# A change to a kernel

A Trainium2 kernel in raw Bass for eight cores. Each change is traced through the code before it is run; then its result is given, and at the end why.

## The inputs

From the reference program:

~~~python
kernel_name = 'mk_recurrent_d2_jaxref_1024_f71ae9'
~~~

The reference program's inputs, by name, type and shape, before any split over the cores:

~~~text
L0_attn_x: float32 [8, 2048, 1024]
L0_attn_Wz: float32 [1024, 1024]
L0_attn_bz: float32 [1024]
L0_attn_Wh: float32 [1024, 1024]
L0_attn_bh: float32 [1024]
L0_ffn_w_gate: int32 [3072, 1024]
L0_ffn_w_up: int32 [3072, 1024]
L0_ffn_w_down: int32 [1024, 3072]
L1_attn_W_qkv: float32 [3072, 1024]
L1_ffn_W_r: float32 [1024, 1024]
L1_ffn_W_k: float32 [1024, 1024]
L1_ffn_W_v: float32 [1024, 1024]
L1_ffn_mu_r: float32 [1024]
L1_ffn_mu_k: float32 [1024]
~~~

## The kernel

This version passes the check below. Parts that the changes do not touch are left out, as marked.

~~~python
import collections
import contextlib
import numpy as np
import ml_dtypes
import concourse.bass as bass
import concourse.mybir as mybir
from concourse.bass_utils import run_bass_kernel_spmd
F32 = mybir.dt.float32
BF16 = mybir.dt.bfloat16
I32 = mybir.dt.int32
AF = mybir.ActivationFunctionType
ALU = mybir.AluOpType
AX = mybir.AxisListType
D, T, H = 1024, 2048, 3072
HT = 1024
SP = 512
NC8, NM, NT = 8, 24, 16
QSCALE = float(D) ** -0.5
FSCALE = 1.0 / (127.0 * 127.0)
EPS_LN = 1e-5
EPS_A = 1e-8
XN = 0
HB = XN + 16384
X1 = HB + 24576
XRK = X1 + 16384
TMP = XRK + 16384
WR = TMP + 8192
ZZ = WR + 8192
ST = ZZ + 10240
SQ = ST + 2048
COLS = SQ + 2048
KACT, WQ, WK = HB, HB + 8192, HB + 16384
PT0, PB = HB, HB + 16384
XRH, XKH = (XRK, X1), (XRK + 8192, X1 + 8192)
WD = ZZ
HS = ZZ + 6144
GG = HS + 2048
MD, ACCX, ACCQ = ST, HS, ST
AQK = ZZ
class Sem:
    def __init__(self, h, name):
        self.h, self.name, self.n = h, name, 0
class Line:
    def __init__(self, eng, sem=None, own=False):
        self.eng, self.sem, self.own, self.seen = eng, sem, own, {}
    def after(self, *toks):
        if self.own:
            toks += ((self.sem, self.sem.n),)
        for t in toks:
            if t is not None and t[1] > self.seen.get(t[0].name, 0):
                self.eng.wait_ge(t[0].h, t[1])
                self.seen[t[0].name] = t[1]
    def did(self, ins):
        ins.then_inc(self.sem.h, 1)
        self.sem.n += 1
        return (self.sem, self.sem.n)
def build_program():
    nc = bass.Bass("TRN2", target_bir_lowering=False)
    te, ve, se = nc.tensor, nc.vector, nc.scalar
    def din(name, shape, dt):
        return nc.dram_tensor(name, shape, dt, kind="ExternalInput").ap()
# ... lines 62 to 65 left out
    cb = din("cb", [128, 32], F32)
# ... lines 67 to 75 left out
    onesd = din("onesd", [128, 128], BF16)
    identd = din("identd", [128, 128], BF16)
    out = nc.dram_tensor("out", [D, T], F32, kind="ExternalOutput").ap()
    x1s = nc.dram_tensor("x1s", [NC8, 128, T], F32, kind="Internal").ap()
    gs = nc.dram_tensor("gs", [NC8, 128, T], BF16, kind="Internal").ap()
    es = contextlib.ExitStack()
    S = es.enter_context(nc.sbuf_tensor("S", [128, COLS], BF16))
    ones = es.enter_context(nc.sbuf_tensor("ones", [128, 128], BF16))
    ident = es.enter_context(nc.sbuf_tensor("ident", [128, 128], BF16))
    CB = es.enter_context(nc.sbuf_tensor("CB", [128, 64], F32))
    BN = es.enter_context(nc.sbuf_tensor("BN", [128, 16 * 12], F32))
    MV = es.enter_context(nc.sbuf_tensor("MV", [128, 64], F32))
    DG = es.enter_context(nc.sbuf_tensor("DG", [128, 256], BF16))
    PS = es.enter_context(nc.psum_tensor("PS", [128, 4096], F32))
    def bf(col, n):
        return S[:, col:col + n]
    def fp(col, n):
        return S[:, col:col + 2 * n].bitcast(F32)
    def sem(name):
        return Sem(es.enter_context(nc.semaphore(name)), name)
    def sems(name, n):
        return [sem(f"{name}{i}") for i in range(n)]
    DGB = DG[:, 0:8]
    PE, DVE, ACT = Line(te, sem("s_pe")), Line(ve, sem("s_dve"), True), Line(se, sem("s_act"), True)
    POOL, SYN = Line(nc.gpsimd, sem("s_pool"), True), Line(nc.sync)
    def dma(line, dst, src, s):
        line.eng.dma_start(dst, src).then_inc(s.h, 16)
        s.n += 16
        return (s, s.n)
    def dma_t(dst, src, s):
        SYN.eng.dma_start_transpose(dst, src).then_inc(s.h, 16)
        s.n += 16
        return (s, s.n)
    bank_free = [None] * 8
    ring = collections.deque(range(8))
    def bank():
        b = ring[0]
        ring.rotate(-1)
        PE.after(bank_free[b])
        return b
    def ps(b, n=512):
        return PS[:, b * 512:b * 512 + n]
    def psb(b):
        return PS[:, b * 512:(b + 1) * 512].bitcast(BF16)
    def mms(dst, pairs):
        n = len(pairs)
        for i, (l, r) in enumerate(pairs):
            ins = te.matmul(dst, l, r, start=(i == 0), stop=(i == n - 1))
        return PE.did(ins)
    def mul(o, a, b):
        return DVE.did(ve.tensor_mul(o, a, b))
    def chunks(ap, c):
        return ap.rearrange("p (c j) -> p c j", c=c)
    wseq = []
    w_sem = sems("s_w", 8)
    w_free = [None] * 8
    w_tok = []
    def w_load():
        k = len(w_tok)
        if k < len(wseq):
            POOL.after(w_free[k % 8])
            w_tok.append(dma(POOL, bf(WR + (k % 8) * 1024, 1024), wseq[k], w_sem[k % 8]))
    def w_done(k, tok):
        w_free[k % 8] = tok
        w_load()
    def w_tile(k, c):
        return S[:, WR + (k % 8) * 1024 + c * 128:WR + (k % 8) * 1024 + (c + 1) * 128]
# ... lines 143 to 155 left out
    def d_load():
        k = len(d_tok)
        if k < 16:
            POOL.after(d_free[k % 2])
            d_tok.append(dma(POOL, bf(WD + (k % 2) * 3072, 3072), wd[k % 8], d_sem[k % 2]))
    with es:
        c_sem, i_sem = sem("s_c"), sem("s_i")
        xk_sem = sems("s_xk", 8)
        NBZ, BH, MUR, MUK, EPS = 32, 8, 16, 24, 40
        def x_tile(i):
            return fp(X1 + (i % 8) * 2048, 1024)
        xk_tok = []
        def xk_load(i):
            xk_tok.append(dma(SYN, x_tile(i), xk[i * 128:(i + 1) * 128, :], xk_sem[i % 8]))
        xk_load(0)
        i_tok = dma(SYN, ident[:], identd, i_sem)
        for i in range(1, 4):
            xk_load(i)
        eps_tok = DVE.did(ve.memset(CB[:, EPS:EPS + 1], EPS_LN))
        POOL.did(nc.gpsimd.memset(MV[:, 56:60], -0.5))
        ACT.after(eps_tok)
        ACT.did(se.activation(CB[:, EPS + 1:EPS + 2], CB[:, EPS:EPS + 1], AF.Silu))
        PE.after(i_tok)
        ln0_tok = {}
        xn_tok = {}
        xnb_free = [None] * 4
        xfree = {}
        nb_tok, tr_tok = {}, {}
        def ln0_stats(i):
            DVE.after(xk_tok[i])
            x = x_tile(i)
            b = BN[:, i * 12:i * 12 + 12]
            DVE.did(ve.bn_stats(b[:, 0:6], x[:, 0:512]))
            t = DVE.did(ve.bn_stats(b[:, 6:12], x[:, 512:1024]))
            DVE.after(t)
            ln0_tok[i] = DVE.did(ve.bn_aggr(MV[:, i * 2:i * 2 + 2], b))
        def ln0_rstd(i, n=1):
            var = MV[:, i * 2:(i + n) * 2].rearrange("p (t k) -> p t k", k=2)[:, :, 1:2]
            rs, half = [MV[:, o:o + n].rearrange("p (t k) -> p t k", k=1) for o in (32 + i, 56)]
            POOL.after(ln0_tok[i + n - 1])
            t = POOL.did(nc.gpsimd.tensor_scalar(rs, var, EPS_LN, None, ALU.add))
            POOL.after(t)
            t = POOL.did(nc.gpsimd.tensor_tensor(rs, rs, half, ALU.pow))
            for q in range(i, i + n):
                ln0_tok[q] = t
            if n == 1:
                POOL.after(t)
                nb_tok[i] = POOL.did(nc.gpsimd.tensor_scalar(MV[:, 48 + i:49 + i], MV[:, i * 2:i * 2 + 1],
                                                             MV[:, 32 + i:33 + i], -1.0, ALU.mult, ALU.mult))
        def ln0_norm(i, act=False):
            xb = bf(XRK + (i % 4) * 1024, 1024)
            mean, rstd, nb = MV[:, i * 2:i * 2 + 1], MV[:, 32 + i:33 + i], MV[:, 48 + i:49 + i]
            if act:
                ACT.after(nb_tok[i], xnb_free[i % 4])
                t = ACT.did(se.activation(xb, x_tile(i), AF.Identity, scale=rstd, bias=nb))
            else:
                DVE.after(ln0_tok[i], xnb_free[i % 4])
                t = DVE.did(ve.tensor_scalar(xb, x_tile(i), mean, rstd, ALU.subtract, ALU.mult))
            ln0_tok[i] = t
            xfree[i] = t
        def ln0_transpose(i, dve=False, copy=True):
            xb = bf(XRK + (i % 4) * 1024, 1024)
            PE.after(ln0_tok[i])
            b = bank()
            for c in range(NC8):
                ins = te.transpose(psb(b)[:, c * 128:(c + 1) * 128], xb[:, c * 128:(c + 1) * 128], ident[:])
            t = PE.did(ins)
            xnb_free[i % 4] = t
            tr_tok[i] = (b, t)
            if copy:
                ln0_copy(i, dve)
        def ln0_copy(i, dve=False):
            b, t = tr_tok[i]
            h, off = i // 8, (i % 8) * 128
            dst = chunks(bf(XN + h * 8192, 8192), 8)[:, :, off:off + 128]
            if dve:
                DVE.after(t)
                t = DVE.did(ve.tensor_copy(dst, chunks(psb(b), 8)))
            else:
                ACT.after(t)
                t = ACT.did(se.activation(dst, chunks(psb(b), 8), AF.Identity))
            bank_free[b] = t
            xn_tok[i] = t
        def w_pair():
            w_load()
            w_load()
        def keep_warm(n):
            for _ in range(n):
                te.matmul(PS[:, 7 * 512:7 * 512 + 128], ident[:], ident[:], start=True, stop=True)
        ln0_stats(0)
        ln0_rstd(0)
        POOL.after(xk_tok[1])
        w_pair()
        ln0_norm(0, True)
        ln0_transpose(0)
        keep_warm(16)
        ln0_stats(1)
        ln0_rstd(1)
        SYN.after(ln0_tok[1])
        xk_load(4)
        xk_load(5)
        w_pair()
        ln0_norm(1, True)
        ln0_transpose(1, True, False)
        keep_warm(8)
        ln0_stats(2)
        ln0_rstd(2)
        SYN.after(ln0_tok[2])
        xk_load(6)
        xk_load(7)
        c_tok = dma(SYN, CB[:, 0:32], cb, c_sem)
        c_tok = dma(SYN, ones[:], onesd, c_sem)
        ln0_norm(2, True)
        ln0_transpose(2)
        ln0_stats(3)
        ln0_rstd(3)
        w_pair()
        ln0_copy(1, True)
        ln0_norm(3)
        ln0_transpose(3, True)
        keep_warm(10)
        ln0_stats(4)
        ln0_rstd(4)
        ln0_norm(4, True)
        ln0_stats(5)
        ln0_rstd(5)
        w_pair()
        def span1_a():
            ln0_norm(5, True)
            ln0_stats(6)
            ln0_rstd(6)
        def span1_b():
            ln0_transpose(5)
            ln0_norm(6, True)
            ln0_stats(7)
            ln0_rstd(7)
        early0 = [span1_a, span1_b, lambda: ln0_norm(7), lambda: None]
        early0_mid = [None, lambda: ln0_transpose(4), lambda: ln0_transpose(6), lambda: ln0_transpose(7, True)]
        late0 = collections.deque()
        for i in range(8, NT, 4):
            late0.append(lambda i=i: [ln0_stats(q) for q in range(i, i + 4)])
            late0.append(lambda i=i: (ln0_rstd(i, 4), [ln0_norm(q) for q in range(i, i + 4)]))
            late0.append(lambda: None)
            late0.append(lambda i=i: [ln0_transpose(q) for q in range(i, i + 2)])
            late0.append(lambda i=i: [ln0_transpose(q) for q in range(i + 2, i + 4)])
        hs_free = collections.deque([None] * 4)
        hs_slot = collections.deque(range(4))
        h_tok = {}
        def xn_span(h, c, s):
            return S[:, XN + h * 8192 + c * 1024 + s * 512:XN + h * 8192 + c * 1024 + (s + 1) * 512]
        def gate_up(h, m, s, k, mid=None):
            PE.after(w_tok[k])
            bg = bank()
            mm = mms(ps(bg), [(w_tile(k, c), xn_span(h, c, s)) for c in range(NC8)])
            q = hs_slot[0]
            hs_slot.rotate(-1)
            sil = bf(HS + q * 512, 512)
            ACT.after(mm, hs_free.popleft())
            at = ACT.did(se.activation(sil, ps(bg), AF.Silu, scale=1.0 / 127.0))
            bank_free[bg] = at
            if mid:
                mid()
            PE.after(w_tok[k + 1])
            bu = bank()
            mm = mms(ps(bu), [(w_tile(k + 1, c), xn_span(h, c, s)) for c in range(NC8)])
            DVE.after(mm, at)
            vt = mul(bf(HB + m * 1024 + s * 512, 512), sil, ps(bu))
            bank_free[bu] = vt
            hs_free.append(vt)
            h_tok[m, s] = vt
            return mm
        x1_sem = sems("s_x1", 8)
        xs_sem = sems("s_xs", 8)
        x_tok, xs_tok, x1_tok = {}, {}, {}
        g_free = [None, None]
        mix_free = [None, None]
        scan_tok = {}
        CAR = 48
        def x_load(h, e):
            x_tok[h, e] = dma(SYN, fp(X1 + e * 2048, 1024), xt[e * 128:(e + 1) * 128, h * HT:(h + 1) * HT], x1_sem[e])
        acc_tok = {}
        sq_free = [None]
        HILO = [TMP + i * 1024 for i in range(4)]
        def stat_chunk(h, e):
            accx, accq, sq = fp(ACCX, 1024), fp(ACCQ, 1024), fp(SQ, 1024)
            xe = fp(X1 + e * 2048, 1024)
            ACT.after(x1_tok[h, e], sq_free[0])
            if e == 0:
                DVE.after()
                ACT.after((DVE.sem, DVE.sem.n))
                acc_tok[h] = ACT.did(se.activation(accq, xe, AF.Square))
                return
            t = ACT.did(se.activation(sq, xe, AF.Square))
            DVE.after()
            DVE.did(ve.tensor_add(accx, fp(X1, 1024) if e == 1 else accx, xe))
            DVE.after(t, acc_tok[h])
            sq_free[0] = acc_tok[h] = DVE.did(ve.tensor_add(accq, accq, sq))
            if e < 6:
                return
            for i, a in enumerate((accx, accq)):
                DVE.after(mix_free[0])
                t = DVE.did(ve.tensor_copy(bf(HILO[2 * i], 1024), a))
                DVE.after(t)
                acc_tok[h] = DVE.did(ve.tensor_sub(bf(HILO[2 * i + 1], 1024), a, bf(HILO[2 * i], 1024)))
        def down_mix(h, e, kd, k):
            gslot = GG + (e % 2) * 1024
            PE.after(d_tok[kd])
            gt = None
            for s in range(2):
                b = bank()
                if e == 0:
                    PE.after(h_tok[NM - 1, s])
                mm = mms(ps(b), [(S[:, WD + (kd % 2) * 3072 + m * 128:WD + (kd % 2) * 3072 + (m + 1) * 128],
                                  bf(HB + m * 1024 + s * 512, 512)) for m in range(NM)])
                ACT.after(mm, g_free[e % 2])
                gt = ACT.did(se.activation(bf(gslot + s * 512, 512), ps(b), AF.Silu, scale=FSCALE))
                bank_free[b] = gt
            d_free[kd % 2] = mm
            d_load()
            if e:
                stat_chunk(h, e - 1)
            av = fp(TMP + (e % 2) * 4096, 1024)
            zv = fp(TMP + (e % 2) * 4096 + 2048, 1024)
            PE.after(w_tok[k], w_tok[k + 1])
            for s in range(2):
                c0 = slice(s * 512, (s + 1) * 512)
                b = bank()
                mm = mms(ps(b), [(w_tile(k, c), xn_span(h, c, s)) for c in range(NC8)])
                ACT.after(mm, mix_free[e % 2])
                at = ACT.did(se.activation(av[:, c0], ps(b), AF.Tanh, scale=0.5, bias=CB[:, NBZ + e:NBZ + e + 1]))
                bank_free[b] = at
                b = bank()
                mm = mms(ps(b), [(w_tile(k + 1, c), xn_span(h, c, s)) for c in range(NC8)])
                DVE.after(at)
                zt = DVE.did(ve.tensor_scalar(zv[:, c0], av[:, c0], 0.5, 0.5, ALU.mult, ALU.add))
                DVE.after(zt, mm)
                bt = DVE.did(ve.scalar_tensor_tensor(zv[:, c0], ps(b), CB[:, BH + e:BH + e + 1], zv[:, c0],
                                                     ALU.add, ALU.mult))
                bank_free[b] = bt
            w_done(k, mm)
            w_done(k + 1, mm)
            t = DVE.did(ve.tensor_scalar(av, av, -0.5, 0.5 + EPS_A, ALU.mult, ALU.add))
            DVE.after(t, bt, scan_tok.get(e))
            init = 0.0 if h == 0 else CB[:, CAR + e:CAR + e + 1]
            t = DVE.did(ve.tensor_tensor_scan(zv, av, zv, init, ALU.mult, ALU.add))
            DVE.after(t)
            if h == 0:
                scan_tok[e] = DVE.did(ve.tensor_copy(CB[:, CAR + e:CAR + e + 1], zv[:, 1023:1024]))
            DVE.after(gt)
            t = mul(zv, zv, bf(gslot, 1024))
            g_free[e % 2] = t
            DVE.after(t, x_tok[h, e])
            x1v = fp(X1 + e * 2048, 1024)
            t = DVE.did(ve.tensor_add(x1v, zv, x1v))
            mix_free[e % 2] = t
            x1_tok[h, e] = t
            SYN.after(t)
            xs_tok[h, e] = dma(SYN, x1s[e, :, h * HT:(h + 1) * HT], x1v, xs_sem[e])
            return mm
        xn1_tok = {}
        xrk_tok = {}
        def ln1_steps(h, xn_ready):
            XR, XK = XRH[h], XKH[h]
            st = {}
            xb, sq = bf(SQ, 1024), bf(SQ + 1024, 1024)
            stats = [(fp(ST, 512), fp(ST + 1024, 512)), (fp(SQ, 512), fp(SQ + 1024, 512))]
            def cast():
                xe = fp(X1 + 7 * 2048, 1024)
                DVE.after(x1_tok[h, 7], acc_tok[h])
                st["xb"] = DVE.did(ve.tensor_copy(xb, xe))
                ACT.after(x1_tok[h, 7], sq_free[0])
                st["sq"] = ACT.did(se.activation(sq, xe, AF.Square))
            def sums():
                for s in range(2):
                    c = slice(s * 512, (s + 1) * 512)
                    hl = [bf(o, 1024)[:, c] for o in HILO]
                    PE.after(acc_tok[h], st["xb"])
                    b = bank()
                    st["mx", s] = (b, mms(ps(b), [(ones[:], r) for r in (hl[0], hl[1], xb[:, c])]))
                    PE.after(st["sq"])
                    b = bank()
                    st["mq", s] = (b, mms(ps(b), [(ones[:], r) for r in (hl[2], hl[3], sq[:, c])]))
            def stat():
                tok = [None, None]
                for s in range(2):
                    mub, rstd = stats[s]
                    (bx, mx), (bq, mq) = st["mx", s], st["mq", s]
                    DVE.after(mx, st["mq", 1][1])
                    t = DVE.did(ve.tensor_scalar(mub, ps(bx), 1.0 / D, None, ALU.mult))
                    bank_free[bx] = t
                    DVE.after(t)
                    t = mul(rstd, mub, mub)
                    DVE.after(t, mq)
                    tok[s] = DVE.did(ve.scalar_tensor_tensor(rstd, ps(bq), 1.0 / D, rstd, ALU.mult, ALU.subtract))
                    bank_free[bq] = tok[s]
                for f, kw in ((AF.Ln, dict(bias=CB[:, EPS:EPS + 1])), (AF.Exp, dict(scale=-0.5))):
                    for s in range(2):
                        ACT.after(tok[s])
                        tok[s] = ACT.did(se.activation(stats[s][1], stats[s][1], f, **kw))
                st["rstd"] = tok
            def affine(q, s):
                mub, rstd = stats[s]
                xq = chunks(fp(X1 + q * 8192, 4096), 4)[:, :, s * 512:(s + 1) * 512]
                tq = chunks(fp(TMP + q * 4096, 2048), 4)
                mb = bass.broadcast_tensor_aps(xq, mub.rearrange("p (c j) -> p c j", c=1))[1]
                rb = bass.broadcast_tensor_aps(xq, rstd.rearrange("p (c j) -> p c j", c=1))[1]
                dst = chunks(bf(XN + h * 8192 + q * 4096, 4096), 4)[:, :, s * 512:(s + 1) * 512]
                DVE.after(st["mq", 1][1])
                t = DVE.did(ve.tensor_sub(tq, xq, mb))
                DVE.after(t, st["rstd"][s], xn_ready)
                xn1_tok[h, s] = mul(dst, tq, rb)
            steps = [lambda: None, cast, lambda: (sums(), stat())]
            for s in range(2):
                for q in range(2):
                    steps.append(lambda q=q, s=s: affine(q, s))
            def edge():
                xf = chunks(bf(XN + h * 8192, 8192), 8)[:, :, 0:1]
                DVE.after(xn1_tok[h, 0], xn1_tok[h, 1])
                if h == 1:
# ... lines 475 to 505 left out
        def step(queue, n=1):
            for _ in range(n):
                if queue:
                    queue.popleft()()
        pe_tok = None
        late1 = None
        for h in range(2):
# ... lines 513 to 515 left out
            for n, (m, s) in enumerate(order):
                k = wpos + 2 * m
                if m == 0:
                    for i in range(8 * h + 4 * s, 8 * h + 4 * s + 4):
                        PE.after(xn_tok[i])
                first = h == 0 and n < 8
                mm = gate_up(h, m, s, k, early0_mid[n] if first and n < 4 else None)
                if first and n < 4:
                    early0[n]()
                if first and n == 3:
                    SYN.after(w_tok[7])
                    for i in range(8, NT):
                        SYN.after(xfree[i - 8])
                        xk_load(i)
# ... lines 530 to 562 left out
        RS, TS, GO = GG, HS, ZZ
# ... lines 564 to 566 left out
        g_tok = {}
# ... lines 568 to 570 left out
        def more_loads():
            nonlocal wvt_tok, fold_tok
            for c in range(NC8):
                fold_tok = dma(POOL, bf(WQ + c * 1024, 1024), wqn[c], f_sem)
                yield
                fold_tok = dma(POOL, bf(WK + c * 1024, 1024), wkn[c], f_sem)
                yield
            POOL.after(xn1_tok[1, 1])
            for c in range(NC8):
                wvt_tok = dma(POOL, bf(TMP + c * 1024, 1024), wvt[c], wvt_sem)
                yield
        def ps2(b):
            return PS[:, b * 512:(b + 2) * 512]
        def both_spans(k, col):
            bs = []
            for s in range(2):
                b = bank()
                mm = mms(ps(b), [(w_tile(k, c), S[:, col + c * 1024 + s * 512:col + c * 1024 + (s + 1) * 512])
                                 for c in range(NC8)])
                bs.append(b)
            assert bs[1] == bs[0] + 1
            return bs, mm
        more = more_loads()
        for h in range(2):
            XR, XK = XRH[h], XKH[h]
# ... lines 596 to 612 left out
            for o in range(NC8):
# ... lines 614 to 631 left out
                SYN.after(t_free)
                go_tok[o % 2] = g_tok[o, h] = dma(SYN, gs[o, :, h * HT:(h + 1) * HT], gv, go_sem[o % 2])
                if h == 0:
                    step(late1, 2 if o in (1, 3) else 1)
                next(more, None)
            wpos += 2 * NC8
            rk_pe = mm
        PE.after(fold_tok)
        aq_tok = None
        for c in range(NC8):
            for hf in range(2):
                b = bank()
                mm = mms(ps(b), [(S[:, WQ + e * 1024 + c * 128:WQ + e * 1024 + (c + 1) * 128],
                                  S[:, WK + e * 1024 + hf * 512:WK + e * 1024 + (hf + 1) * 512]) for e in range(NC8)])
                ACT.after(mm, t_free, *go_tok)
                aq_tok = ACT.did(se.activation(bf(AQK + c * 1024 + hf * 512, 512), ps(b), AF.Identity))
                bank_free[b] = aq_tok
        fold_pe = mm
        VV, YY = X1, XRK
        v_tok = {}
        y_tok = {}
        def xn_tile(tt, c):
            col = XN + (tt // 8) * 8192 + c * 1024 + (tt % 8) * 128
            return S[:, col:col + 128]
        def v_unit(tt, hf):
            PE.after(wvt_tok)
            b = bank()
            mm = mms(ps(b), [(xn_tile(tt, c), S[:, TMP + c * 1024 + hf * 512:TMP + c * 1024 + (hf + 1) * 512])
                             for c in range(NC8)])
            DVE.after(mm, *[xs_tok[1, e] for e in range(NC8)])
            v_tok[tt, hf] = DVE.did(ve.tensor_copy(bf(VV + tt * 1024 + hf * 512, 512), ps(b)))
            bank_free[b] = v_tok[tt, hf]
        def y_unit(e, q):
            PE.after(aq_tok)
            b = bank()
            mm = mms(ps(b), [(S[:, AQK + c * 1024 + e * 128:AQK + c * 1024 + (e + 1) * 128], xn_span(q // 2, c, q % 2))
                             for c in range(NC8)])
            DVE.after(mm)
            y_tok[e, q] = DVE.did(ve.tensor_copy(bf(YY + e * 2048 + q * 512, 512), ps(b)))
            bank_free[b] = y_tok[e, q]
        vq = collections.deque((tt, hf) for tt in range(NT) for hf in range(2))
        for e in range(NC8):
            y_unit(e, 0)
        for _ in range(8):
            v_unit(*vq.popleft())
        ring = collections.deque([4, 5, 6, 7])
        s_free = list(bank_free[0:4])
        pt_sem = sems("s_pt", 4)
        pb_free = [None] * 4
        pt_tok = {}
        pt_free = [None, None]
        XC, GC, RB = WR, WR + 4096, WR + 6144
        OUTC = [ZZ + 8192, ZZ + 9216, ST, ST + 1024]
        xc_sem, gc_sem, o_sem = sems("s_xc", 4), sems("s_gc", 4), sems("s_o", 4)
        xc_tok, gc_tok, o_tok = {}, {}, {}
        fin_free = [None] * 4
        rb_tok = {}
        rbuf_free = [None, None]
        dg_free = [None]
        def fin_load(n):
            q, dc = n // 8, n % 8
            SYN.after(fin_free[n % 4], rk_pe, xs_tok[0, dc], xs_tok[1, dc], g_tok[dc, q // 2])
            xc_tok[n] = dma(SYN, fp(XC + (n % 4) * 1024, 512), x1s[dc, :, q * 512:(q + 1) * 512], xc_sem[n % 4])
            gc_tok[n] = dma(SYN, bf(GC + (n % 4) * 512, 512), gs[dc, :, q * 512:(q + 1) * 512], gc_sem[n % 4])
        for n in range(4):
            fin_load(n)
        def mx(j, i):
            return CB[:, 56 + (j % 2) * 4 + i:57 + (j % 2) * 4 + i]
        exp_tok = {}
        def scores(j):
            for e in range(NC8):
                PE.after(y_tok[e, j // 4])
            PE.after(*s_free)
            t = []
            for sp in range(4):
                mm = mms(ps(sp), [(S[:, YY + c * 2048 + j * 128:YY + c * 2048 + (j + 1) * 128],
                                   xn_span(sp // 2, c, sp % 2)) for c in range(NC8)])
                if sp % 2:
                    DVE.after(mm, exp_tok.get(j - 2))
                    t.append(DVE.did(ve.reduce_max(mx(j, sp // 2), PS[:, (sp - 1) * 512:(sp + 1) * 512], axis=AX.X)))
            DVE.after(*t)
            t = DVE.did(ve.tensor_scalar(mx(j, 2), mx(j, 0), mx(j, 1), -QSCALE, ALU.max, ALU.mult))
            ACT.after(t, pb_free[j % 4], fold_pe)
            exp_tok[j] = ACT.did(se.activation(bf(PB + (j % 4) * 2048, 2048), PS[:, 0:2048], AF.Exp, scale=QSCALE,
                                               bias=mx(j, 2), accum_out=mx(j, 3)))
            s_free[:] = [exp_tok[j]]
        def p_transpose(j):
            q, i = j // 4, j % 4
            dst = chunks(bf(PT0 + (q % 2) * 8192, 8192), 16)[:, :, i * 128:(i + 1) * 128]
            SYN.after(exp_tok[j], pt_free[q % 2], fold_pe)
            pt_tok[j] = pb_free[j % 4] = dma_t(dst, bf(PB + (j % 4) * 2048, 2048), pt_sem[j % 4])
        dg_tok = {}
        def recip(j):
            q, i = j // 4, j % 4
            DVE.after(exp_tok[j])
            rc = CB[:, 42 + (j % 4):43 + (j % 4)]
            t = DVE.did(ve.reciprocal(rc, mx(j, 3)))
            DVE.after(t, dg_free[0])
            t = DVE.did(ve.tensor_scalar(DG[:, 0:128], ident[:], rc, None, ALU.mult))
            DVE.after(t)
            dg_tok[j] = DVE.did(ve.scalar_tensor_tensor(DG[:, 128:256], ident[:], rc, DG[:, 0:128],
                                                        ALU.mult, ALU.subtract))
        def spread(j):
            q, i = j // 4, j % 4
            b = bank()
            PE.after(dg_tok[j])
            te.matmul(PS[:, b * 512:b * 512 + 128], ones[:], DG[:, 0:128], start=True, stop=False)
            mm = PE.did(te.matmul(PS[:, b * 512:b * 512 + 128], ones[:], DG[:, 128:256], start=False, stop=True))
            dg_free[0] = mm
            DVE.after(mm, rbuf_free[q % 2])
            rb_tok[q] = DVE.did(ve.tensor_copy(fp(RB + (q % 2) * 1024 + i * 256, 128), PS[:, b * 512:b * 512 + 128]))
            bank_free[b] = rb_tok[q]
        def av_mms(q, dc, lo=0, hi=512):
            for tt in range(NT):
                PE.after(v_tok[tt, dc // 4])
            for j in range(4 * q, 4 * q + 4):
                PE.after(pt_tok[j])
            b = bank()
            mm = mms(ps(b, hi - lo), [(S[:, VV + tt * 1024 + dc * 128:VV + tt * 1024 + (dc + 1) * 128],
                                       S[:, PT0 + (q % 2) * 8192 + tt * 512 + lo:PT0 + (q % 2) * 8192 + tt * 512 + hi])
                                      for tt in range(NT)])
            pt_free[q % 2] = mm
            return b, mm
        def av_scale(q, dc):
            n = q * 8 + dc
            DVE.after(rb_tok[q], gc_tok[n], o_tok.get(n - 4))
            rbuf_free[q % 2] = mul(fp(OUTC[n % 4], 512), fp(RB + (q % 2) * 1024, 512), bf(GC + (n % 4) * 512, 512))
        def av_out(q, dc, b, mm, lo=0, hi=512):
            n = q * 8 + dc
            ov = fp(OUTC[n % 4], 512)[:, lo:hi]
            DVE.after(mm, xc_tok[n])
            t = mul(ov, ps(b, hi - lo), ov)
            bank_free[b] = t
            DVE.after(t)
            t = DVE.did(ve.tensor_add(ov, ov, fp(XC + (n % 4) * 1024, 512)[:, lo:hi]))
            fin_free[n % 4] = t
            SYN.after(t)
            o_tok[n] = dma(SYN, out[dc * 128:(dc + 1) * 128, q * 512 + lo:q * 512 + hi], ov, o_sem[n % 4])
            if n + 4 < 32:
                fin_load(n + 4)
        def av_unit(q, dc):
            b, mm = av_mms(q, dc)
            av_scale(q, dc)
            av_out(q, dc, b, mm)
        late = collections.deque()
        for j in range(NT):
            q, i = j // 4, j % 4
            scores(j)
            if i:
                p_transpose(j)
            if j:
                spread(j - 1)
            if q < 3:
                y_unit(2 * i, q + 1)
                y_unit(2 * i + 1, q + 1)
            if q == 0:
                late.extend(lambda u=vq.popleft(): v_unit(*u) for _ in range(6))
            else:
                late.extend([lambda q=q, d=2 * i: av_unit(q - 1, d), lambda q=q, d=2 * i + 1: av_unit(q - 1, d)])
            while len(late) > 2:
                late.popleft()()
            if not i:
                p_transpose(j)
            recip(j)
        while late:
            late.popleft()()
        bank_free[0:4] = s_free * 4
        ring.extend([0, 1, 2, 3])
        first = av_mms(3, 0)
        spread(NT - 1)
        av_scale(3, 0)
        av_out(3, 0, *first)
        for dc in range(1, 7):
            av_unit(3, dc)
        two = [(av_mms(3, 7, lo, lo + 256), lo) for lo in (0, 256)]
        av_scale(3, 7)
        for u, lo in two:
            av_out(3, 7, *u, lo, lo + 256)
        SYN.after(*[o_tok[n] for n in range(28, 32)])
    return nc
def pack_w(W, nM, nK):
    W = np.asarray(W)
    W4 = W.reshape(nM, 128, nK, 128)
    return np.ascontiguousarray(W4.transpose(0, 3, 2, 1)).reshape(nM, 128, nK * 128)
def cols(v):
    return np.asarray(v, np.float32).reshape(NC8, 128).T
# ... lines 818 to 839 left out
def kernel(L0_attn_x, L0_attn_Wz, L0_attn_bz, L0_attn_Wh, L0_attn_bh,
# ... lines 841 to 843 left out
    B = x.shape[0]
# ... lines 845 to 860 left out
~~~

## The check

Each version is built for the chip and then run in the instruction-level simulator with its race detector on. The run must end, and the outputs must be finite and agree with the reference within bounds. A version can fail by a data race, a semaphore race, a deadlock, NaN or inf, wrong values, a read of memory that it has not written, or a refusal by the build. The simulator fills memory that was never written with NaN and refuses most reads of bytes that still belong to an earlier tile. The race detector takes semaphore waits and drains, with what follows from them, as order. Queue order serves between TensorE's matmuls and transposes, except in the row-tile case below; on another engine it does not order a compute instruction's write after an earlier compute instruction's read, whatever the distance. It also counts as data races, when nothing orders them, two engines on one PSUM bank and 32-partition quadrant, reads included; two matmuls from different row tiles of one tiling mode into one bank and quadrant; and two Pool instructions in which different Q7 cores both read or both write the same 16 partitions, the cores being counted from each operand's start partition. A wait on an engine's compute instruction covers its earlier compute instructions. Most reads of SBUF or PSUM bytes last written under another tensor's name are refused, padding included.

## Change 1, to the kernel above

~~~diff
--- before.py
+++ after.py
@@ -30,7 +30,7 @@
 SQ = ST + 2048
 COLS = SQ + 2048
 KACT, WQ, WK = HB, HB + 8192, HB + 16384
-PT0, PB = HB, HB + 16384
+PT, PB = (HB, HB + 8192, TMP), HB + 16384
 XRH, XKH = (XRK, X1), (XRK + 8192, X1 + 8192)
 WD = ZZ
 HS = ZZ + 6144
@@ -85,7 +85,7 @@
     CB = es.enter_context(nc.sbuf_tensor("CB", [128, 64], F32))
     BN = es.enter_context(nc.sbuf_tensor("BN", [128, 16 * 12], F32))
     MV = es.enter_context(nc.sbuf_tensor("MV", [128, 64], F32))
-    DG = es.enter_context(nc.sbuf_tensor("DG", [128, 256], BF16))
+    DG = es.enter_context(nc.sbuf_tensor("DG", [128, 8], BF16))
     PS = es.enter_context(nc.psum_tensor("PS", [128, 4096], F32))
     def bf(col, n):
         return S[:, col:col + n]
@@ -165,12 +165,17 @@
         def x_tile(i):
             return fp(X1 + (i % 8) * 2048, 1024)
         xk_tok = []
+        def w_pair():
+            w_load()
+            w_load()
         def xk_load(i):
             xk_tok.append(dma(SYN, x_tile(i), xk[i * 128:(i + 1) * 128, :], xk_sem[i % 8]))
         xk_load(0)
         i_tok = dma(SYN, ident[:], identd, i_sem)
-        for i in range(1, 4):
+        for i in range(1, 8):
             xk_load(i)
+        c_tok = dma(SYN, CB[:, 0:32], cb, c_sem)
+        c_tok = dma(SYN, ones[:], onesd, c_sem)
         eps_tok = DVE.did(ve.memset(CB[:, EPS:EPS + 1], EPS_LN))
         POOL.did(nc.gpsimd.memset(MV[:, 56:60], -0.5))
         ACT.after(eps_tok)
@@ -180,7 +185,7 @@
         xn_tok = {}
         xnb_free = [None] * 4
         xfree = {}
-        nb_tok, tr_tok = {}, {}
+        nb_tok, tr_tok, both_tok = {}, {}, {}
         def ln0_stats(i):
             DVE.after(xk_tok[i])
             x = x_tile(i)
@@ -189,19 +194,28 @@
             t = DVE.did(ve.bn_stats(b[:, 6:12], x[:, 512:1024]))
             DVE.after(t)
             ln0_tok[i] = DVE.did(ve.bn_aggr(MV[:, i * 2:i * 2 + 2], b))
+        def ln0_stats_act(i):
+            x, m = x_tile(i), MV[:, 60:61]
+            junk = bf(XRK + (i % 4) * 1024, 1024)
+            ACT.after(xk_tok[i])
+            t = ACT.did(se.activation(junk, x, AF.Identity, scale=-1.0 / (32 * D), accum_out=m))
+            ACT.after(t)
+            ln0_tok[i] = ACT.did(se.activation(junk, x, AF.Square, scale=1.0 / 32, bias=m,
+                                               accum_out=MV[:, i * 2 + 1:i * 2 + 2]))
         def ln0_rstd(i, n=1):
             var = MV[:, i * 2:(i + n) * 2].rearrange("p (t k) -> p t k", k=2)[:, :, 1:2]
             rs, half = [MV[:, o:o + n].rearrange("p (t k) -> p t k", k=1) for o in (32 + i, 56)]
-            POOL.after(ln0_tok[i + n - 1])
+            POOL.after(*[ln0_tok[q] for q in range(i, i + n)])
             t = POOL.did(nc.gpsimd.tensor_scalar(rs, var, EPS_LN, None, ALU.add))
             POOL.after(t)
             t = POOL.did(nc.gpsimd.tensor_tensor(rs, rs, half, ALU.pow))
             for q in range(i, i + n):
                 ln0_tok[q] = t
-            if n == 1:
-                POOL.after(t)
-                nb_tok[i] = POOL.did(nc.gpsimd.tensor_scalar(MV[:, 48 + i:49 + i], MV[:, i * 2:i * 2 + 1],
-                                                             MV[:, 32 + i:33 + i], -1.0, ALU.mult, ALU.mult))
+        def ln0_bias(i, act=False):
+            m, f = (MV[:, 60:61], 32.0) if act else (MV[:, i * 2:i * 2 + 1], -1.0)
+            POOL.after(ln0_tok[i])
+            nb_tok[i] = POOL.did(nc.gpsimd.tensor_scalar(MV[:, 48 + i:49 + i], m, MV[:, 32 + i:33 + i], f,
+                                                         ALU.mult, ALU.mult))
         def ln0_norm(i, act=False):
             xb = bf(XRK + (i % 4) * 1024, 1024)
             mean, rstd, nb = MV[:, i * 2:i * 2 + 1], MV[:, 32 + i:33 + i], MV[:, 48 + i:49 + i]
@@ -236,54 +250,62 @@
                 t = ACT.did(se.activation(dst, chunks(psb(b), 8), AF.Identity))
             bank_free[b] = t
             xn_tok[i] = t
-        def w_pair():
-            w_load()
-            w_load()
+        def ln0_copy_both(i):
+            b, t = tr_tok[i]
+            h, off = i // 8, (i % 8) * 128
+            dst = chunks(bf(XN + h * 8192, 8192), 8)[:, :, off:off + 128]
+            src = chunks(psb(b), 8)
+            DVE.after(t)
+            tv = DVE.did(ve.tensor_copy(dst[:, 0:4, :], src[:, 0:4, :]))
+            ACT.after(t)
+            ta = ACT.did(se.activation(dst[:, 4:8, :], src[:, 4:8, :], AF.Identity))
+            both_tok[i] = tv
+            bank_free[b] = xn_tok[i] = ta
         def keep_warm(n):
             for _ in range(n):
                 te.matmul(PS[:, 7 * 512:7 * 512 + 128], ident[:], ident[:], start=True, stop=True)
         ln0_stats(0)
         ln0_rstd(0)
+        ln0_bias(0)
         POOL.after(xk_tok[1])
         w_pair()
         ln0_norm(0, True)
-        ln0_transpose(0)
-        keep_warm(16)
+        ln0_transpose(0, True, False)
+        keep_warm(24)
         ln0_stats(1)
         ln0_rstd(1)
-        SYN.after(ln0_tok[1])
-        xk_load(4)
-        xk_load(5)
+        ln0_bias(1)
         w_pair()
+        ln0_stats_act(2)
         ln0_norm(1, True)
         ln0_transpose(1, True, False)
-        keep_warm(8)
-        ln0_stats(2)
-        ln0_rstd(2)
-        SYN.after(ln0_tok[2])
-        xk_load(6)
-        xk_load(7)
-        c_tok = dma(SYN, CB[:, 0:32], cb, c_sem)
-        c_tok = dma(SYN, ones[:], onesd, c_sem)
+        keep_warm(4)
+        ln0_stats(3)
+        ln0_copy(0, True)
+        ln0_rstd(2, 2)
+        ln0_bias(2, True)
+        w_pair()
         ln0_norm(2, True)
-        ln0_transpose(2)
-        ln0_stats(3)
-        ln0_rstd(3)
-        w_pair()
+        ln0_norm(3)
+        ln0_transpose(3, True, False)
         ln0_copy(1, True)
-        ln0_norm(3)
-        ln0_transpose(3, True)
+        ln0_copy(3, True)
+        ln0_transpose(2, True, False)
+        ln0_copy_both(2)
         keep_warm(10)
         ln0_stats(4)
         ln0_rstd(4)
+        ln0_bias(4)
         ln0_norm(4, True)
         ln0_stats(5)
         ln0_rstd(5)
+        ln0_bias(5)
         w_pair()
         def span1_a():
             ln0_norm(5, True)
             ln0_stats(6)
             ln0_rstd(6)
+            ln0_bias(6)
         def span1_b():
             ln0_transpose(5)
             ln0_norm(6, True)
@@ -291,13 +313,15 @@
             ln0_rstd(7)
         early0 = [span1_a, span1_b, lambda: ln0_norm(7), lambda: None]
         early0_mid = [None, lambda: ln0_transpose(4), lambda: ln0_transpose(6), lambda: ln0_transpose(7, True)]
+        x_sem = sems("s_xt", 4)
+        def ln0_dma(i):
+            SYN.after(ln0_tok[i])
+            dst = chunks(bf(XN + 8192, 8192), 8)[:, :, (i % 8) * 128:(i % 8 + 1) * 128]
+            xn_tok[i] = xnb_free[i % 4] = dma_t(dst, bf(XRK + (i % 4) * 1024, 1024), x_sem[i % 4])
         late0 = collections.deque()
-        for i in range(8, NT, 4):
-            late0.append(lambda i=i: [ln0_stats(q) for q in range(i, i + 4)])
-            late0.append(lambda i=i: (ln0_rstd(i, 4), [ln0_norm(q) for q in range(i, i + 4)]))
-            late0.append(lambda: None)
-            late0.append(lambda i=i: [ln0_transpose(q) for q in range(i, i + 2)])
-            late0.append(lambda i=i: [ln0_transpose(q) for q in range(i + 2, i + 4)])
+        for i in range(8, NT):
+            late0.append(lambda i=i: (ln0_stats(i), ln0_rstd(i)))
+            late0.append(lambda i=i: (ln0_norm(i), ln0_dma(i)))
         hs_free = collections.deque([None] * 4)
         hs_slot = collections.deque(range(4))
         h_tok = {}
@@ -333,9 +357,9 @@
         CAR = 48
         def x_load(h, e):
             x_tok[h, e] = dma(SYN, fp(X1 + e * 2048, 1024), xt[e * 128:(e + 1) * 128, h * HT:(h + 1) * HT], x1_sem[e])
-        acc_tok = {}
+        acc_tok, hl_tok = {}, {}
         sq_free = [None]
-        HILO = [TMP + i * 1024 for i in range(4)]
+        HILO = [TMP + 4096 + i * 1024 for i in range(4)]
         def stat_chunk(h, e):
             accx, accq, sq = fp(ACCX, 1024), fp(ACCQ, 1024), fp(SQ, 1024)
             xe = fp(X1 + e * 2048, 1024)
@@ -347,16 +371,25 @@
                 return
             t = ACT.did(se.activation(sq, xe, AF.Square))
             DVE.after()
-            DVE.did(ve.tensor_add(accx, fp(X1, 1024) if e == 1 else accx, xe))
+            src = fp(X1, 1024) if e == 1 else fp(TMP, 1024) if e == 7 else accx
+            accx = fp(TMP, 1024) if e >= 6 else accx
+            if e == 6:
+                DVE.after(mix_free[0])
+            ta = DVE.did(ve.tensor_add(accx, src, xe))
+            if e == 7:
+                DVE.after(ta)
+                hilo(0, accx)
             DVE.after(t, acc_tok[h])
             sq_free[0] = acc_tok[h] = DVE.did(ve.tensor_add(accq, accq, sq))
-            if e < 6:
-                return
-            for i, a in enumerate((accx, accq)):
-                DVE.after(mix_free[0])
-                t = DVE.did(ve.tensor_copy(bf(HILO[2 * i], 1024), a))
-                DVE.after(t)
-                acc_tok[h] = DVE.did(ve.tensor_sub(bf(HILO[2 * i + 1], 1024), a, bf(HILO[2 * i], 1024)))
+            if e == 7:
+                DVE.after(acc_tok[h])
+                acc_tok[h] = hilo(1, accq)
+        def hilo(i, a):
+            DVE.after(mix_free[1])
+            t = DVE.did(ve.tensor_copy(bf(HILO[2 * i], 1024), a))
+            DVE.after(t)
+            hl_tok[i] = DVE.did(ve.tensor_sub(bf(HILO[2 * i + 1], 1024), a, bf(HILO[2 * i], 1024)))
+            return hl_tok[i]
         def down_mix(h, e, kd, k):
             gslot = GG + (e % 2) * 1024
             PE.after(d_tok[kd])
@@ -417,24 +450,14 @@
         def ln1_steps(h, xn_ready):
             XR, XK = XRH[h], XKH[h]
             st = {}
-            xb, sq = bf(SQ, 1024), bf(SQ + 1024, 1024)
             stats = [(fp(ST, 512), fp(ST + 1024, 512)), (fp(SQ, 512), fp(SQ + 1024, 512))]
-            def cast():
-                xe = fp(X1 + 7 * 2048, 1024)
-                DVE.after(x1_tok[h, 7], acc_tok[h])
-                st["xb"] = DVE.did(ve.tensor_copy(xb, xe))
-                ACT.after(x1_tok[h, 7], sq_free[0])
-                st["sq"] = ACT.did(se.activation(sq, xe, AF.Square))
             def sums():
-                for s in range(2):
-                    c = slice(s * 512, (s + 1) * 512)
-                    hl = [bf(o, 1024)[:, c] for o in HILO]
-                    PE.after(acc_tok[h], st["xb"])
-                    b = bank()
-                    st["mx", s] = (b, mms(ps(b), [(ones[:], r) for r in (hl[0], hl[1], xb[:, c])]))
-                    PE.after(st["sq"])
-                    b = bank()
-                    st["mq", s] = (b, mms(ps(b), [(ones[:], r) for r in (hl[2], hl[3], sq[:, c])]))
+                for i, key in enumerate(("mx", "mq")):
+                    PE.after(hl_tok[i])
+                    for s in range(2):
+                        b = bank()
+                        st[key, s] = (b, mms(ps(b), [(ones[:], bf(HILO[2 * i + k], 1024)[:, s * 512:(s + 1) * 512])
+                                                     for k in range(2)]))
             def stat():
                 tok = [None, None]
                 for s in range(2):
@@ -464,7 +487,7 @@
                 t = DVE.did(ve.tensor_sub(tq, xq, mb))
                 DVE.after(t, st["rstd"][s], xn_ready)
                 xn1_tok[h, s] = mul(dst, tq, rb)
-            steps = [lambda: None, cast, lambda: (sums(), stat())]
+            steps = [lambda: None, lambda: stat_chunk(h, 7), lambda: None, lambda: (sums(), stat())]
             for s in range(2):
                 for q in range(2):
                     steps.append(lambda q=q, s=s: affine(q, s))
@@ -517,7 +540,7 @@
                 k = wpos + 2 * m
                 if m == 0:
                     for i in range(8 * h + 4 * s, 8 * h + 4 * s + 4):
-                        PE.after(xn_tok[i])
+                        PE.after(xn_tok[i], both_tok.get(i))
                 first = h == 0 and n < 8
                 mm = gate_up(h, m, s, k, early0_mid[n] if first and n < 4 else None)
                 if first and n < 4:
@@ -637,17 +660,18 @@
             wpos += 2 * NC8
             rk_pe = mm
         PE.after(fold_tok)
-        aq_tok = None
-        for c in range(NC8):
-            for hf in range(2):
+        aq_tok = {}
+        for hf in range(2):
+            for c in range(NC8):
                 b = bank()
                 mm = mms(ps(b), [(S[:, WQ + e * 1024 + c * 128:WQ + e * 1024 + (c + 1) * 128],
                                   S[:, WK + e * 1024 + hf * 512:WK + e * 1024 + (hf + 1) * 512]) for e in range(NC8)])
                 ACT.after(mm, t_free, *go_tok)
-                aq_tok = ACT.did(se.activation(bf(AQK + c * 1024 + hf * 512, 512), ps(b), AF.Identity))
-                bank_free[b] = aq_tok
+                aq_tok[hf] = ACT.did(se.activation(bf(AQK + c * 1024 + hf * 512, 512), ps(b), AF.Identity))
+                bank_free[b] = aq_tok[hf]
         fold_pe = mm
         VV, YY = X1, XRK
+        pt_free = [None] * 3
         v_tok = {}
         y_tok = {}
         def xn_tile(tt, c):
@@ -659,10 +683,11 @@
             mm = mms(ps(b), [(xn_tile(tt, c), S[:, TMP + c * 1024 + hf * 512:TMP + c * 1024 + (hf + 1) * 512])
                              for c in range(NC8)])
             DVE.after(mm, *[xs_tok[1, e] for e in range(NC8)])
+            pt_free[2] = mm
             v_tok[tt, hf] = DVE.did(ve.tensor_copy(bf(VV + tt * 1024 + hf * 512, 512), ps(b)))
             bank_free[b] = v_tok[tt, hf]
         def y_unit(e, q):
-            PE.after(aq_tok)
+            PE.after(aq_tok[e // 4])
             b = bank()
             mm = mms(ps(b), [(S[:, AQK + c * 1024 + e * 128:AQK + c * 1024 + (e + 1) * 128], xn_span(q // 2, c, q % 2))
                              for c in range(NC8)])
@@ -672,27 +697,25 @@
         vq = collections.deque((tt, hf) for tt in range(NT) for hf in range(2))
         for e in range(NC8):
             y_unit(e, 0)
-        for _ in range(8):
+        while ring[0] != 4:
+            ring.rotate(-1)
+        for _ in range(4):
             v_unit(*vq.popleft())
         ring = collections.deque([4, 5, 6, 7])
         s_free = list(bank_free[0:4])
         pt_sem = sems("s_pt", 4)
         pb_free = [None] * 4
         pt_tok = {}
-        pt_free = [None, None]
-        XC, GC, RB = WR, WR + 4096, WR + 6144
+        XC, GC = WR, WR + 4096
         OUTC = [ZZ + 8192, ZZ + 9216, ST, ST + 1024]
         xc_sem, gc_sem, o_sem = sems("s_xc", 4), sems("s_gc", 4), sems("s_o", 4)
         xc_tok, gc_tok, o_tok = {}, {}, {}
         fin_free = [None] * 4
-        rb_tok = {}
-        rbuf_free = [None, None]
-        dg_free = [None]
         def fin_load(n):
             q, dc = n // 8, n % 8
-            SYN.after(fin_free[n % 4], rk_pe, xs_tok[0, dc], xs_tok[1, dc], g_tok[dc, q // 2])
-            xc_tok[n] = dma(SYN, fp(XC + (n % 4) * 1024, 512), x1s[dc, :, q * 512:(q + 1) * 512], xc_sem[n % 4])
-            gc_tok[n] = dma(SYN, bf(GC + (n % 4) * 512, 512), gs[dc, :, q * 512:(q + 1) * 512], gc_sem[n % 4])
+            POOL.after(fin_free[n % 4], rk_pe, xs_tok[0, dc], xs_tok[1, dc], g_tok[dc, q // 2])
+            xc_tok[n] = dma(POOL, fp(XC + (n % 4) * 1024, 512), x1s[dc, :, q * 512:(q + 1) * 512], xc_sem[n % 4])
+            gc_tok[n] = dma(POOL, bf(GC + (n % 4) * 512, 512), gs[dc, :, q * 512:(q + 1) * 512], gc_sem[n % 4])
         for n in range(4):
             fin_load(n)
         def mx(j, i):
@@ -712,35 +735,21 @@
             DVE.after(*t)
             t = DVE.did(ve.tensor_scalar(mx(j, 2), mx(j, 0), mx(j, 1), -QSCALE, ALU.max, ALU.mult))
             ACT.after(t, pb_free[j % 4], fold_pe)
-            exp_tok[j] = ACT.did(se.activation(bf(PB + (j % 4) * 2048, 2048), PS[:, 0:2048], AF.Exp, scale=QSCALE,
-                                               bias=mx(j, 2), accum_out=mx(j, 3)))
+            pb = bf(PB + (j % 4) * 2048, 2048)
+            lg, nb = [CB[:, 42 + (j % 2) * 2 + i:43 + (j % 2) * 2 + i] for i in range(2)]
+            t = ACT.did(se.activation(pb, PS[:, 0:2048], AF.Exp, scale=QSCALE, bias=mx(j, 2), accum_out=mx(j, 3)))
+            ACT.after(t)
+            t = ACT.did(se.activation(lg, mx(j, 3), AF.Ln))
+            ACT.after(t)
+            t = ACT.did(se.activation(nb, lg, AF.Identity, scale=-1.0, bias=mx(j, 2)))
+            ACT.after(t)
+            exp_tok[j] = ACT.did(se.activation(pb, PS[:, 0:2048], AF.Exp, scale=QSCALE, bias=nb))
             s_free[:] = [exp_tok[j]]
         def p_transpose(j):
             q, i = j // 4, j % 4
-            dst = chunks(bf(PT0 + (q % 2) * 8192, 8192), 16)[:, :, i * 128:(i + 1) * 128]
-            SYN.after(exp_tok[j], pt_free[q % 2], fold_pe)
+            dst = chunks(bf(PT[q % 3], 8192), 16)[:, :, i * 128:(i + 1) * 128]
+            SYN.after(exp_tok[j], pt_free[q % 3], fold_pe)
             pt_tok[j] = pb_free[j % 4] = dma_t(dst, bf(PB + (j % 4) * 2048, 2048), pt_sem[j % 4])
-        dg_tok = {}
-        def recip(j):
-            q, i = j // 4, j % 4
-            DVE.after(exp_tok[j])
-            rc = CB[:, 42 + (j % 4):43 + (j % 4)]
-            t = DVE.did(ve.reciprocal(rc, mx(j, 3)))
-            DVE.after(t, dg_free[0])
-            t = DVE.did(ve.tensor_scalar(DG[:, 0:128], ident[:], rc, None, ALU.mult))
-            DVE.after(t)
-            dg_tok[j] = DVE.did(ve.scalar_tensor_tensor(DG[:, 128:256], ident[:], rc, DG[:, 0:128],
-                                                        ALU.mult, ALU.subtract))
-        def spread(j):
-            q, i = j // 4, j % 4
-            b = bank()
-            PE.after(dg_tok[j])
-            te.matmul(PS[:, b * 512:b * 512 + 128], ones[:], DG[:, 0:128], start=True, stop=False)
-            mm = PE.did(te.matmul(PS[:, b * 512:b * 512 + 128], ones[:], DG[:, 128:256], start=False, stop=True))
-            dg_free[0] = mm
-            DVE.after(mm, rbuf_free[q % 2])
-            rb_tok[q] = DVE.did(ve.tensor_copy(fp(RB + (q % 2) * 1024 + i * 256, 128), PS[:, b * 512:b * 512 + 128]))
-            bank_free[b] = rb_tok[q]
         def av_mms(q, dc, lo=0, hi=512):
             for tt in range(NT):
                 PE.after(v_tok[tt, dc // 4])
@@ -748,19 +757,15 @@
                 PE.after(pt_tok[j])
             b = bank()
             mm = mms(ps(b, hi - lo), [(S[:, VV + tt * 1024 + dc * 128:VV + tt * 1024 + (dc + 1) * 128],
-                                       S[:, PT0 + (q % 2) * 8192 + tt * 512 + lo:PT0 + (q % 2) * 8192 + tt * 512 + hi])
+                                       S[:, PT[q % 3] + tt * 512 + lo:PT[q % 3] + tt * 512 + hi])
                                       for tt in range(NT)])
-            pt_free[q % 2] = mm
+            pt_free[q % 3] = mm
             return b, mm
-        def av_scale(q, dc):
-            n = q * 8 + dc
-            DVE.after(rb_tok[q], gc_tok[n], o_tok.get(n - 4))
-            rbuf_free[q % 2] = mul(fp(OUTC[n % 4], 512), fp(RB + (q % 2) * 1024, 512), bf(GC + (n % 4) * 512, 512))
         def av_out(q, dc, b, mm, lo=0, hi=512):
             n = q * 8 + dc
             ov = fp(OUTC[n % 4], 512)[:, lo:hi]
-            DVE.after(mm, xc_tok[n])
-            t = mul(ov, ps(b, hi - lo), ov)
+            DVE.after(mm, xc_tok[n], gc_tok[n], o_tok.get(n - 4))
+            t = mul(ov, ps(b, hi - lo), bf(GC + (n % 4) * 512, 512)[:, lo:hi])
             bank_free[b] = t
             DVE.after(t)
             t = DVE.did(ve.tensor_add(ov, ov, fp(XC + (n % 4) * 1024, 512)[:, lo:hi]))
@@ -771,40 +776,26 @@
                 fin_load(n + 4)
         def av_unit(q, dc):
             b, mm = av_mms(q, dc)
-            av_scale(q, dc)
             av_out(q, dc, b, mm)
-        late = collections.deque()
+        late = collections.deque(lambda u=vq.popleft(): v_unit(*u) for _ in range(7))
         for j in range(NT):
             q, i = j // 4, j % 4
             scores(j)
-            if i:
-                p_transpose(j)
-            if j:
-                spread(j - 1)
+            p_transpose(j)
             if q < 3:
                 y_unit(2 * i, q + 1)
                 y_unit(2 * i + 1, q + 1)
             if q == 0:
-                late.extend(lambda u=vq.popleft(): v_unit(*u) for _ in range(6))
+                late.extend(lambda u=vq.popleft(): v_unit(*u) for _ in range((6, 5, 5, 5)[i]))
             else:
                 late.extend([lambda q=q, d=2 * i: av_unit(q - 1, d), lambda q=q, d=2 * i + 1: av_unit(q - 1, d)])
-            while len(late) > 2:
+            while len(late) > (7 if q < 3 else (6, 5, 4, 0)[i]):
                 late.popleft()()
-            if not i:
-                p_transpose(j)
-            recip(j)
-        while late:
-            late.popleft()()
         bank_free[0:4] = s_free * 4
         ring.extend([0, 1, 2, 3])
-        first = av_mms(3, 0)
-        spread(NT - 1)
-        av_scale(3, 0)
-        av_out(3, 0, *first)
-        for dc in range(1, 7):
+        for dc in range(7):
             av_unit(3, dc)
         two = [(av_mms(3, 7, lo, lo + 256), lo) for lo in (0, 256)]
-        av_scale(3, 7)
         for u, lo in two:
             av_out(3, 7, *u, lo, lo + 256)
         SYN.after(*[o_tok[n] for n in range(28, 32)])
~~~

### Trace

1. Hunks, in order.
- `PT` becomes three buffers (HB, HB+8192, TMP). `DG` shrinks to [128, 8].
- All eight `xk_load` calls and the `cb`/`ones` loads move to the front; `w_pair` moves up.
- New `ln0_stats_act` (ACT, accumulator into `MV[:, 60:61]` and `MV[:, 2i+1]`). `ln0_rstd` waits on all its tiles. The bias moves into `ln0_bias`.
- New `ln0_copy_both`: DVE and ACT each copy half of one PSUM bank. `both_tok` is added.
- The prologue is reordered. `late0` uses a DMA transpose (`ln0_dma`, `x_sem`).
- `HILO` moves to TMP+4096. `stat_chunk` handles e=7 and uses `fp(TMP, 1024)`. `cast` goes; `sums` waits on `hl_tok`.
- The gate loop also waits on `both_tok`. `aq_tok` is kept per half.
- Attention: `pt_free` has three entries, a second Exp normalises, `recip`/`spread`/`av_scale` go, `fin_load` moves to POOL, and the `late` schedule changes.

2. Does the kernel build as far as the prologue? `DGB = DG[:, 0:8]` still fits the [128, 8] tensor. The printed users of `DG[:, 0:256]` (`recip`, `spread`) are removed. `MV[:, 60:61]` lies within 64 columns and outside the -0.5 constants in 56:60. `bf` outputs with fp32 `accum_out` are the same form as the Exp in `scores`. No printed operand puts GpSimd on PSUM, since `ln0_bias` touches only `MV`.

3. Is tile 2 normalised correctly through the ACT statistics? The first activation accumulates -x/(32·1024) over 1024 elements, so m = -mean/32. The second accumulates (x/32 + m)², which sums to Σ(x-mean)²/1024, the variance, into `MV[:, 5:6]`. `ACT.after(t)` orders the bias read after the accumulator write. `ln0_rstd(2, 2)` reads `var` at columns 5 and 7 and waits on `ln0_tok[2]` (ACT) and `ln0_tok[3]` (DVE `bn_aggr`). Column 4 is never written, and the `[:, :, 1:2]` slice skips it. `ln0_bias(2, True)` gives m·rstd·32 = -mean·rstd. The `junk` slot XRK+2048 is later overwritten by `ln0_norm(2, True)`, whose `ACT.after` adds ACT's own last token. The arithmetic and the order both hold.

4. Which banks do the prologue transposes take? The ring starts at 0. `ln0_transpose(0)` gets bank 0, tile 1 bank 1, tile 3 bank 2, tile 2 bank 3. `keep_warm` writes bank 7 only. Each `bank_free` entry is `None` at that point, so PE waits only on `ln0_tok[i]`. `ln0_copy(0, True)`, `(1, True)` and `(3, True)` are DVE alone on banks 0, 1 and 2, each behind `DVE.after(t)` on its transpose.

5. Are the two halves of `ln0_copy_both(2)` ordered? `b, t = tr_tok[2]` gives bank 3 and the PE token of the eighth transpose. `src = chunks(psb(b), 8)` is 1024 bf16, the whole 2 KiB bank. DVE reads `src[:, 0:4, :]`, bytes 0 to 1023 of all 128 partitions. ACT reads `src[:, 4:8, :]`, bytes 1024 to 2047 of the same partitions, so all four quadrants are shared.
DVE executes `DVE.after(t)`: a wait on `s_pe` and on its own last instruction, `ln0_copy(3, True)`. ACT executes `ACT.after(t)`: a wait on `s_pe` and on its own last instruction, `ln0_norm(2, True)`. The token `tv` goes only into `both_tok[2]`; ACT does not wait on it.

6. Does any order follow by transitivity? For DVE before ACT, ACT would need a token produced after `tv`. Its waits are the transpose of tile 2 and its own norm, both earlier than `tv`. For ACT before DVE, DVE would need a token after `ta`, which is issued later and unknown to it. Both copies are released by the same increment of `s_pe`. The Trainium skill, "PSUM — Partial Sum Buffer", states that two engines on one bank and quadrant collide even when both read and even at disjoint columns. The check counts this case as a data race, reads included. The pair is unordered on every schedule.

7. Is anything met before step 5's pair? The early loads write eight distinct `x_tile` slots, each with its own `xk_sem`. `i_tok` is still waited on by `PE.after(i_tok)`. The removed `SYN.after(ln0_tok[1])` and `SYN.after(ln0_tok[2])` only delayed loads into untouched slots. `c_sem` takes two DMAs as before; its waiter is in lines left out. `ln0_bias(0)` and `(1)` wait on the POOL pow token through `ln0_tok[i]`, and `ln0_norm(i, True)` waits on `nb_tok[i]`. `ln0_norm(3)` on DVE waits on the pow token. Each POOL operand starts at partition 0. Nothing earlier fails.

8. Reuse of bank 3: `bank_free[3] = ta` omits `tv`. At m=0, s=0 the gate loop runs `PE.after(xn_tok[i], both_tok.get(i))` for i=0..3 before any `bank()` returns 3 again, so that write-after-read is closed.

9. `ln0_dma`: it waits on the norm token, and `xnb_free[i % 4]` becomes the DMA token, so norm i+4 waits for it. `late0` grows from 10 to 16 entries; the lines that step it (530 to 562) are left out. Whether all 16 run before `xn_tok[8..15]` is read cannot be traced here. All transposes issue from SYN, one stream.

10. `stat_chunk`: for e=6, called inside `down_mix(h, 7)`, `accx` goes to TMP..TMP+2048, the `av` slot of e=6, behind `DVE.after(mix_free[0])`. `down_mix(h, 7)` uses TMP+4096 onward, so there is no overlap. `hilo` writes TMP+4096..8192 behind `mix_free[1]`. `sums` waits on `hl_tok[i]`, and `affine` waits on `st["mq", 1][1]` before it overwrites TMP. When the next half's `down_mix` reaches TMP depends on stepping lines that are left out.

11. Attention counts. v units: 4 + 7 + (6+5+5+5) = 32, the length of `vq`. At q=0 the queue is trimmed to 7. From j=4 to j=11 two entries come and two leave, so the last v unit leaves at j=7, ahead of the first `av_unit`. `p_transpose(8)` writes PT[2] = TMP behind `pt_free[2]`, the last v matmul. For q=3, PT[0] is rewritten at j=12; the eight units of block 0 follow seven v units in the queue and are all popped by j=11 (16 pops over j=4..11, 15 needed). The four early v units use banks 4 to 7, matching the new ring. `lg`/`nb` in CB 42..45 are ACT-only with own waits. The second Exp has bias -max·s - ln(sum), which yields normalised probabilities. `av_out` now carries `gc_tok[n]` and `o_tok.get(n - 4)`, the waits that left with `av_scale`.

12. Weighing. The DVE and ACT reads of bank 3 in `ln0_copy_both(2)` have no semaphore between them, occur in the prologue, and are unordered on every schedule. The open points of steps 9 and 10 come later and are only possible. The version is expected to fail first by a PSUM bank conflict, a data race.

Verdict before the run: it fails with a data race (chance of passing: 3 in 100).

### Result

The version failed with a data race.

~~~text
PsumBankConflict: PSUM bank conflict (core 0): DVE READ(PS) and the earlier Activation READ(PS) both use PSUM bank 3, partitions 0-31, and nothing orders them: the earlier instruction is Activation instruction #7 and engine DVE is only synchronized with Activation instructions through #6.
Prior Instruction I-202 : ACT Activation out=[dt.bfloat16@S_set+4352:[[104448, 128], [1024, 4], [1, 128]]] in=[dt.bfloat16@PS_set+3584:[[8192, 128], [1, 512]], 0, 1, 0] func=ActivationFunctionType.Identity  update:S[s_act]++1
Current Instruction I-199 : DVE TensorCopy out=[dt.bfloat16@S_set+256:[[104448, 128], [1024, 4], [1, 128]]] in=[dt.bfloat16@PS_set+3072:[[8192, 128], [1, 512]]]  update:S[s_dve]++1
~~~

## Trying a fix

Steps 5 and 6 found it: I-202 is `ta`, Activation #7, and I-199 is `tv`, both reading PSUM bank 3. DVE knows Activation only through #6, `ln0_norm(2, True)`. ACT must wait for `tv` too; no other printed pair of copies shares a bank unordered.

~~~diff
--- before.py
+++ after.py
@@ -258,5 +258,5 @@
             DVE.after(t)
             tv = DVE.did(ve.tensor_copy(dst[:, 0:4, :], src[:, 0:4, :]))
-            ACT.after(t)
+            ACT.after(t, tv)
             ta = ACT.did(se.activation(dst[:, 4:8, :], src[:, 4:8, :], AF.Identity))
             both_tok[i] = tv
~~~

The wait on `tv` puts ACT's read of bank 3 after DVE's, and `bank_free[3] = ta` then covers both reads. The copy by DVE waits only for the transpose and for DVE's own last instruction, so no cycle arises. The remaining risk is a hidden later fault: the stepping of the 16 `late0` entries and the next half's use of TMP rest on left-out lines. The printed attention waits held when recounted, so a pass is likely. Chance of passing: 82 in 100.

The patched version passed the check.

The pass confirms that the wait on `tv` closes the bank 3 fault and that no later check failed; the patched version was not run on a chip. The patch is a cure: ACT's read now really follows DVE's. It gives up the overlap of the two halves that `ln0_copy_both` sought, and makes `both_tok` redundant. Having DVE wait for `ta` would be the mirror cure. The forecast's doubts rested on left-out lines.

## Why change 1 failed

The rule is in the check and in the Trainium skill, "PSUM — Partial Sum Buffer": two engines on one bank and quadrant collide, reads and disjoint columns included. Before the change, `ln0_copy` emptied each transposed tile's bank with one engine alone, so there was no second reader to order.

A chip would likely be harmed too (not run): both reads wait for the same increment and otherwise only for their own engine's last instruction (on DVE, `ln0_copy(3, True)`), so they can overlap, and that page reports status 1004 and wrong data for colliding readers.

The trace in hindsight. Steps 4, 5 and 6 decided it, and they hold: the bank count, the shared quadrants and the missing order. Step 8 rested on the left-out `order` starting at m=0, s=0; in the patched version `ta` follows `tv`, so `bank_free[3] = ta` covers both reads without that assumption. Steps 7, 9 and 10 left points open on unprinted lines: the waiter of `c_sem`, the stepping of the 16 `late0` entries, and the reuse of TMP. The patched version keeps those lines and passes, which settles them for the simulator only. The trace named no second fault.

To carry over. When a change splits the evacuation of one PSUM tile between VectorE and ScalarE by columns, compute the bank and quadrant of each half. If a bank and a quadrant of it are common to both, a shared wait on the producer is not enough; one access must be ordered after the other, by a wait on its token or through a chain of other waits. The same holds for any two engines that access one bank and quadrant, whether they read or write and however the bytes are divided.
